# A change to a kernel

A Trainium2 kernel in raw Bass. Each change is traced through the code before it is run; then its result is given, and at the end why.

## The inputs

From the reference program:

~~~python
kernel_name = 'mk_flamingo_gated_d2_seqx_r4_414dc5'
~~~

The reference program's inputs, by name, type and shape:

~~~text
x: float32 [8, 112, 256]
ctx_768: float32 [8, 375, 192]
g_xattn: float32 [2]
g_ffn: float32 [2]
L0_xattn_Wq: float32 [256, 256]
L0_xattn_bq: float32 [256]
L0_xattn_Wk: float32 [192, 256]
L0_xattn_bk: float32 [256]
L0_xattn_Wv: float32 [192, 256]
L0_xattn_bv: float32 [256]
L0_xattn_Wo: float32 [256, 256]
L0_xattn_bo: float32 [256]
L0_ffn_ln_gamma: float32 [256]
L0_ffn_ln_beta: float32 [256]
L0_ffn_abel_w: float32 [256, 256]
L0_ffn_abel_b: float32 [256]
L0_ffn_moe_gate_w: float32 [256, 8]
L0_ffn_moe_gate_b: float32 [8]
L0_ffn_ew1: float32 [8, 256, 512]
L0_ffn_eb1: float32 [8, 512]
L0_ffn_ew2: float32 [8, 512, 256]
L0_ffn_eb2: float32 [8, 256]
L0_ffn_gens: float32 [3, 256, 256]
L0_ffn_gc_w: float32 [512, 1]
L0_ffn_gc_b: float32 [1]
L1_xattn_Wq: float32 [256, 1024]
L1_xattn_Wk: float32 [192, 1024]
L1_xattn_Wv: float32 [192, 1024]
L1_xattn_Wo: float32 [1024, 256]
L1_xattn_bo: float32 [256]
L1_xattn_q_down: float32 [256, 32]
L1_xattn_q_up: float32 [32, 1024]
L1_xattn_q_alpha: float32 [1]
L1_xattn_k_down: float32 [192, 32]
L1_xattn_k_up: float32 [32, 1024]
L1_xattn_k_alpha: float32 [1]
L1_xattn_v_down: float32 [192, 32]
L1_xattn_v_up: float32 [32, 1024]
L1_xattn_v_alpha: float32 [1]
L1_xattn_o_down: float32 [1024, 32]
L1_xattn_o_up: float32 [32, 256]
L1_xattn_o_alpha: float32 [1]
L1_xattn_Wk_ipa: float32 [192, 1024]
L1_xattn_Wv_ipa: float32 [192, 1024]
L1_ffn_Wg_s: float32 [512, 256]
L1_ffn_Wu_s: float32 [512, 256]
L1_ffn_Wd_s: float32 [256, 512]
L1_ffn_Wg: float32 [8, 512, 256]
L1_ffn_Wu: float32 [8, 512, 256]
L1_ffn_Wd: float32 [8, 256, 512]
L1_ffn_Wr: float32 [8, 256]
L1_ffn_rb: float32 [8]
~~~

## The kernel

This version passes the check below. Parts that the changes do not touch are left out, as marked.

~~~python
from contextlib import ExitStack
import concourse.bass as bass
from concourse import mybir
F32 = mybir.dt.float32
F16 = mybir.dt.float16
U32 = mybir.dt.uint32
ALU = mybir.AluOpType
ACT = mybir.ActivationFunctionType
AX = mybir.AxisListType
B, S, C = 8, 112, 256
KV, CKV = 375, 192
H = 16
K2 = CKV - 128
CHUNK = 125
NCH = KV // CHUNK
T = B * S
HT = T // 2
E = 8
FF = 512
NM = FF // 128
# ... lines 21 to 24 left out
ORG = KV - IPA
RANK = 32
# ... lines 27 to 36 left out
ROWS = _at
PA0 = {"Wq": (0, C), "Wo": (2 * C, C), "abel": (4 * C, C), "gate": (6 * C, E), "router1": (6 * C + 2 * E, E)}
PA0_N = 6 * C + 4 * E
# ... lines 40 to 42 left out
STAGES, CHUNK_N = 3, 2048
# ... lines 44 to 52 left out
FIRST_LAYER = 48
# ... lines 54 to 57 left out
class Layer:
    def __init__(self, index, dim):
# ... lines 60 to 67 left out
        self.keys = KV if index == 0 else ORG
# ... lines 69 to 85 left out
        for n, u in enumerate(self.front):
            self.steps[at[n]].append(("front", u))
        for n, u in enumerate(self.out):
            self.steps[out_at[n]].append(("out", u))
    def units(self, kinds):
        n, found = 0, []
        for h in range(H):
            for kind, u in self.steps[h]:
                if kind in kinds:
                    found.append((h, kind, u, n))
# ... lines 96 to 99 left out
def build(nc, a, out):
    ctx = ExitStack()
    with ctx:
# ... lines 103 to 111 left out
        cT = sb("cT", [128, 2, 2, B * KV], F16)
        ST = sb("ST", [128, 2, STAGE_N])
        W0 = sb("W0", [128, 2, PA0_N], F16)
        WKV0 = sb("WKV0", [128, 4, 2 * C], F16)
        RW = sb("RW", [1, 2, ROWS], F16)
# ... lines 117 to 121 left out
        flat = ST[:, :, :].rearrange("p a n -> p (a n)")
        P_ = flat[0:S, 0:4 * KV].rearrange("p (a j n) -> p a j n", a=2, j=2)
        OB = flat[0:S, 1504:1504 + 1024]
        PT = flat[0:CHUNK, 2528:2528 + 4 * NCH * S].bitcast(F16)\
            .rearrange("p (a j q n) -> p a j q n", a=2, j=2, q=2)
        OT = flat[:, 3872:3872 + 8 * S].bitcast(F16).rearrange("p (t q n) -> p q t n", q=2, t=8)
        SC = flat[0:S, 4100:4100 + 4 * KV].rearrange("p (a j n) -> p a j n", a=2, j=2)
        qu = flat[:, 5600:5600 + 4 * S].bitcast(F16).rearrange("p (a q t n) -> p a q t n", a=2, q=2, t=2)
# ... lines 130 to 141 left out
        lora_s = sb("lora_s", [128, 4])
        gc_b = sb("gc_b", [S, 1])
# ... lines 144 to 146 left out
        router_bias = sb("router_bias", [S, 2, E])
# ... lines 148 to 153 left out
        gam = sb("gam", [S, 4, C])
        b1 = sb("b1", [128, E, NM])
# ... lines 156 to 160 left out
        eb2 = sb("eb2", [E, 2, C], F16)
        zz = sb("zz", [S, 3, B])
        SP2 = ctx.enter_context(nc.psum_tensor("sp", [128, 2, 512], F32))
# ... lines 164 to 170 left out
        rows_dram = [nc.dram_tensor(f"rows{l}", [T + SLOTS, C], F32).ap() for l in range(2)]
# ... lines 172 to 178 left out
        def factors(home):
            return home.rearrange("p (q g k n) -> p q g k n", q=2, g=3, k=2)
# ... lines 181 to 187 left out
        W1F = W1[:, :, :].rearrange("p q n -> p (q n)")
        cF = cT[:, :, :, :].rearrange("p q k n -> p (q k n)")
        BLK = E * PIECE
        EARLY = [(cF, 0, 0, 2), (W1F[:, 0:BLK], 0, 2, 1), (W1F[:, 2 * BLK:3 * BLK], 0, 3, 1)]
        LATE = [(W1F[:, BLK:2 * BLK], 0, 4, 1), (W1F[:, 3 * BLK:4 * BLK], 0, 5, 1), (KT, 1, 0, 3), (VF, 1, 3, 3)]
        block_of = {}
        for home, q, c, n in EARLY + LATE:
            for j in range(n):
                block_of[q, c + j] = home[:, j * BLK:(j + 1) * BLK]
        HOMES0 = [(W1F, 0, 0, 4), (KT, 1, 0, 3), (VF, 1, 3, 1)]
        block0_of = {}
        for home, q, c, n in HOMES0:
            for j in range(n):
                block0_of[q, c + j] = home[:, j * BLK:(j + 1) * BLK]
# ... lines 202 to 214 left out
        old0 = [W0[:, q, 0:1024] for q in range(2)]
# ... lines 216 to 218 left out
        second0 = flat[0:S, 0:B * C].rearrange("p (b n) -> p b n", b=B)
# ... lines 220 to 237 left out
        where = rs(580, 16 * E).rearrange("p (n e) -> p n e", n=16)
# ... lines 239 to 253 left out
        table_homes = [(high1.bitcast(F16), W0[:, 0, :]), (qflat, qflat[:, 2736:3744])]
        sel = sb("sel", [E * NM, NM, NT])
        def w0(name, q, k):
            o, n = PA0[name]
            return W0[:, q, o + k * n:o + (k + 1) * n]
        def row(name, q):
            o, n = ROW[name]
            return RW[0:1, q, o:o + n]
        def bc(ap, shape):
            return ap.broadcast_to(shape)
        names = """x_in small_in ident_set ones_col const_set ones_set below_set eyes_set
            tanh_done lora_scale
            merge_mm merge_added merge_hi merge_lo w1_in chunk_hi chunk_lo
            ln_stats ln_aggr ln_small ln_sqrt ln_norm ln_tmm ln_thi ln_tlo
            cut_up cut_hi cut_lo zero_set zero_out rank_set rank_cleared oh_set rank_mm rank owner_set table table_mm table_set
# ... lines 269 to 275 left out
        s["chunk_in"] = [sem(f"chunk_in{i}") for i in range(STAGES)]
# ... lines 277 to 281 left out
            s[n] = sem(n)
        for n in "e_mm e_hi e_lo e_f e_in".split():
            s[n] = sem(n)
        layers = [Layer(0, 16), Layer(1, 64)]
        V0 = VF[:, 0:4 * NCH * H * 17].bitcast(F32).rearrange("p (a c h d) -> p a c h d", a=2, c=NCH, h=H)
        PT0 = flat[0:CHUNK, 2528:2528 + 4 * NCH * S].rearrange("p (a j n) -> p a j n", a=2, j=2)
# ... lines 288 to 308 stand in the diff
        LORA_CHUNKS = len(lora_parts)
        chunks1 = []
        for j, (c0, w, dst) in enumerate(lora_parts):
            rows = slice(2 * RANK, 3 * RANK) if j < 2 else slice(RANK, 2 * RANK)
            chunks1.append((3 * RANK, w, a["lora"][:, c0:c0 + w], dst, [(rows, 0, w, dst[rows, :])], []))
        def context_cut(dst, j):
            hi = dst[:, 0, j * 2048:(j + 1) * 2048]
            return hi, [(slice(0, 128), 0, 1024, dst[:, 1, j * 2048:j * 2048 + 1024]),
                        (slice(K2, 128), 1024, 1024, hi[K2:128, 1024:2048])]
        for j, name in enumerate(("ki", "vi")):
            chunks1.append((128, 2048, a["w1" + name], *context_cut(WI1, j), []))
        chunks = chunks0 + chunks1
        F0 = len(chunks0)
        def staged(n, c0, w):
# ... lines 323 to 337 stand in the diff
            if name == "o":
                return [(j * C, LO["od"][:, (c0 // C + j) * 128:(c0 // C + j + 1) * 128], LO["ou"]) for j in range(2)]
            return [(0, LO[name + "d"][:, c0 // 1024 * 128:(c0 // 1024 + 1) * 128],
                     LO[name + "u"][:, c0 % 1024:c0 % 1024 + 512])]
        def merge_homes(h):
            c = slice(h * 1024, (h + 1) * 1024)
# ... lines 344 to 347 left out
        for h in range(8):
            merge_stores[h % 2].append(merge_stores[h % 2][-1] + len(merge_homes(h)))
        def merge_product(pe, p):
            if p == 0:
                pe.wait_ge(s["chunk_lo"], F0 + LORA_CHUNKS)
# ... lines 353 to 357 left out
        def merge_add(dve, p):
# ... lines 359 to 365 left out
            dve.scalar_tensor_tensor(x, pb[5][:, :], lora_s[:, p // 4:p // 4 + 1], x, ALU.mult, ALU.add)\
# ... lines 367 to 372 left out
        def merge_lo(dve, h):
            dve.wait_ge(s["merge_hi"], h + 1)
            hi, lo = merge_cut[h % 2]
            rows = slice(0, 128)
            if h in (3, 5):
                rows, lo = slice(K2, 128), hi
            dve.scalar_tensor_tensor(lo[rows], merge_at[h % 2][rows], WS, hi[rows], ALU.mult, ALU.subtract)\
# ... lines 380 to 385 left out
        def merge_store(sp, h):
            sp.wait_ge(s["merge_lo"], h + 1)
            for part, home in merge_homes(h):
                sp.dma_start(home, part).then_inc(s["merge_out"][h % 2], 16)
# ... lines 390 to 402 left out
        def cut_hi(act, n):
            rows, cols, src, hi, lo, lora = chunks[n]
            chunk_arrived(act, n)
            act.activation(hi, staged(n, 0, cols), ACT.Copy,
                           scale=WS if n not in plain else 1.0).then_inc(s["chunk_hi"], 1)
        def lo_pieces(n):
            rows, cols, src, hi, lo, lora = chunks[n]
            return lo if isinstance(lo, list) else [(slice(0, rows), 0, cols, lo)]
        def cut_lo(dve, n, j):
            part, c0, w, dst = lo_pieces(n)[j]
            if j == 0:
                dve.wait_ge(s["chunk_hi"], n + 1)
            x = dve.scalar_tensor_tensor(dst, staged(n, c0, w)[part], WS if n not in plain else 1.0,
                                         chunks[n][3][part, c0:c0 + w], ALU.mult, ALU.subtract)
            if j == len(lo_pieces(n)) - 1:
                x.then_inc(s["chunk_lo"], 1)
        def chunks_vector(dve, first, last):
            for n in range(first, last):
                for j in range(len(lo_pieces(n))):
                    cut_lo(dve, n, j)
# ... lines 423 to 429 stand in the diff
        def norm_vector(dve, r, src, dst):
            st_, ag_, sm_, nn_ = s["ln_stats"], s["ln_aggr"], s["ln_small"], s["ln_norm"]
            use = FREE_NORM[r]
            if use:
                dve.wait_ge(nn_, B * use)
            for b in range(B):
# ... lines 436 to 441 left out
            reciprocal_root(dve, SMALL0[use] + 1, SQRT0[use] + 1, 1, slice(0, B))
# ... lines 443 to 463 left out
        EDGE_PARTS = (slice(0, B - 1), slice(B - 1, B))
# ... lines 465 to 489 left out
        def edge_centre(dve, first, last):
            for b in range(first, last):
                dve.scalar_tensor_tensor(Z[:, b, :], X[:, b, :], mv[:, b, 0:1], gam[:, 0, :], ALU.subtract, ALU.mult)\
                   .then_inc(s["ffn_rest"], 1)
        def edge_twice(dve, first, last):
            for b in range(first, last):
                dve.wait_ge(s["ffn_rest"], b + 1)
                dve.scalar_tensor_tensor(Z[:, b, :], Z[:, b, :], lnc[:, 6, 1, b:b + 1], gam[:, 1, :], ALU.mult, ALU.add)\
                   .then_inc(s["ln_norm"], 1)
        def edge_once(dve, first, last, done):
            for b in range(first, last):
# ... lines 501 to 503 left out
        def edge_turn_at(l, n):
            ks, b0, w = EDGE_TURNS[n]
            i, bank, cols = TURN0[1 + 3 * l] + n, pb[n % 4], slice(b0 * S, (b0 + w) * S)
# ... lines 507 to 562 left out
        def counts(L):
            F, U = len(L.front), len(L.front) + len(L.out)
            hiF = sum(acts(u) for u in L.front)
            hiU = hiF + sum(acts(u) for u in L.out)
            return F, U, hiF, hiU
        def unit_numbers(L, where, bv, bs):
            F, U, hiF, hiU = counts(L)
            if where == "first":
                kinds, n0, s0, h0 = ("front",), F, F, hiF
            elif where == "last":
# ... lines 573 to 578 left out
            for h, kind, u, n in L.units(kinds):
                found.append((h, kind, u, n0 + n, s0 + n, h0 + done))
                done += acts(u)
            return found
        def prologue_units(L):
            found, done = [], 0
            for n, u in enumerate(L.front):
                found.append((0, "front", u, n, n, done))
                done += acts(u)
            return found
        def tail_units(L):
# ... lines 590 to 592 left out
            for n, u in enumerate(L.out):
                found.append((0, "out", u, n0 + n, n0 + n, h0 + done))
# ... lines 595 to 609 left out
        def context_products(w, j, cols, tokens):
            if w is WKV0:
                at = [w[:, n, j * C:(j + 1) * C][:, cols] for n in range(4)]
            else:
                first, second = (w[:, q, j * 2048:(j + 1) * 2048] for q in range(2))
                at = [first[:, 0:1024][:, cols], first[:, 1024:2048][:, cols], first[:, 1024:2048][:, cols],
# ... lines 616 to 618 left out
        def attention_tensor(pe, L):
# ... lines 620 to 627 left out
            def unit(kind, u, n, ns, bv, bs, behind=1):
# ... lines 629 to 644 left out
                elif u[0] == "k":
                    pairs = context_products(kv, kj, slice(u[1] * 128, (u[1] + 1) * 128),
                                             lambda q, k: cT[:, q, k, bass.ds(bv * KV, L.keys)])
                    for i, (w, c) in enumerate(pairs):
                        mm = pe.matmul(bank[:, 0:L.keys], w, c, start=(i == 0), stop=(i == 4))
                elif u[0] in ("v", "w"):
                    m = min(CHUNK, L.keys - u[1] * CHUNK)
                    pairs = context_products(kv, kj + 1, slice(u[2] * L.vw, (u[2] + 1) * L.vw),
                                             lambda q, k: cT[:, q, k, bass.ds(bv * KV + u[1] * CHUNK, m)])
                    for i, (w, c) in enumerate(pairs):
                        mm = pe.matmul(bank[0:m, 0:L.vw], c, w, start=(i == 0), stop=(i == 4))
                elif u[0] == "i":
# ... lines 657 to 662 left out
                elif u[0] == "t":
                    if u[1] == 0:
                        pe.wait_ge(s[f"o_rd{l}"], (bv + 1) * L.groups)
                    for j in range(L.qt):
                        c0 = (u[1] * 4 + j) * 128
                        mm = pe.transpose(bank[:, j * S:(j + 1) * S], OB[:, c0:c0 + 128], identf[0:S, 0:S])
# ... lines 669 to 678 left out
            def scores(bv, bs, p):
# ... lines 680 to 686 left out
                for n, (qa, qb) in enumerate(PARTS):
                    for j, h in enumerate(L.pairs[p]):
                        if l == 0:
                            t, r = h // 8, slice(0, 128)
                            q = qz[:, bs % 2, qa, h, :]
                        else:
                            t, r = h // 2, slice(64 * (h % 2), 64 * (h % 2) + 64)
# ... lines 694 to 730 left out
            def batch(where, bv, bs):
                todo = unit_numbers(L, where, bv, bs)
                at = {u: ns for _, kind, u, n, ns, _ in todo if kind == "out"}
                behind = at[L.out[-1]] - at[L.out[-2]] if at else 1
                for p in range(NP):
# ... lines 736 to 743 left out
                    elif bs:
# ... lines 745 to 749 left out
                    if p < NP - 1:
                        scores(bv, bs, p + 1)
                    elif where != "last":
                        scores(bv + 1, bs + 1, 0)
            for _, kind, u, n, ns, _ in prologue_units(L):
# ... lines 755 to 760 stand in the diff
                batch("middle", b + 1, 2)
            batch("last", B - 1, B - 1)
            turn(B * NP - 1, B * NP - 1)
            weigh(B - 1, B - 1, NP - 2)
            weigh(B - 1, B - 1, NP - 1)
# ... lines 766 to 775 left out
        def q_cuts(L, u, bs):
            for side in range(2):
                r = slice(64 * side, 64 * side + 64)
                h0 = 8 * u[1] + side
                yield (r, lambda q, r=r, h0=h0: qz[r, bs % 2, q, h0:h0 + 7:2, :])
        def attention_scalar(act, L):
            l = L.index
            g_mm, g_hi = s[f"g_mm{l}"], s[f"g_hi{l}"]
            def unit(kind, u, n, ns, bv, bs):
# ... lines 785 to 791 left out
                elif u[0] == "q":
# ... lines 793 to 797 left out
                elif u[0] == "k":
                    act.activation(kT[bs % 2][0][:, u[1], 0:L.keys], bank[:, 0:L.keys], ACT.Copy,
                                   scale=1.0 / WS).then_inc(g_hi, 1)
                elif u[0] == "v":
# ... lines 802 to 835 left out
            def batch(where, bv, bs):
                todo = unit_numbers(L, where, bv, bs)
                for p in range(NP):
                    if bs or p >= 1:
                        hi(bv * NP + p - 1, bs * NP + p - 1)
                    for j in range(2):
                        exps(bv, bs, p, j)
                        for hh, kind, u, n, ns, nh in todo:
                            if hh == 2 * p + j:
                                d = 1 if kind == "front" else -1
# ... lines 846 to 851 stand in the diff
                    ipa_exp(0, 0)
            batch("first", 0, 0)
            with act.Fori(0, (B - 2) // 2) as r:
                b = r * 2 + 1
                batch("middle", b, 1)
                batch("middle", b + 1, 2)
# ... lines 858 to 870 left out
        def attention_vector(dve, L):
# ... lines 872 to 877 left out
            def unit(kind, u, n, ns, nh, bv, bs):
# ... lines 879 to 887 left out
                elif u[0] == "q":
# ... lines 889 to 891 left out
                elif u[0] == "k":
                    x = dve.scalar_tensor_tensor(kT[bs % 2][1][:, u[1], 0:L.keys], bank[:, 0:L.keys], 1.0 / WS,
                                                 kT[bs % 2][0][:, u[1], 0:L.keys], *step)
                elif u[0] == "v":
                    m = min(CHUNK, L.keys - u[1] * CHUNK)
                    c = slice(u[2] * 512, u[2] * 512 + L.vw)
                    x = dve.scalar_tensor_tensor(V[0:m, bs % 2, 1, u[1], c], bank[0:m, 0:L.vw], 1.0 / WS,
                                                 V[0:m, bs % 2, 0, u[1], c], *step)
                elif u[0] == "w":
# ... lines 901 to 903 left out
                elif u[0] == "t":
                    t = slice(u[1] * L.qt, (u[1] + 1) * L.qt)
# ... lines 906 to 909 left out
                elif u[0] == "o":
# ... lines 911 to 959 left out
            def normalise(bv, bs, g):
                group, gs = bv * L.groups + g, bs * L.groups + g
                heads = slice(g * L.grouped, (g + 1) * L.grouped)
# ... lines 963 to 976 left out
            def batch(where, bv, bs):
                todo = unit_numbers(L, where, bv, bs)
                for p in range(NP):
# ... lines 980 to 982 left out
                    for j in range(2):
# ... lines 984 to 987 left out
                                if u[0] == "i":
                                    ipa_rest(bv + d, bs + d)
                        for g in range(L.groups) if j == 0 else ():
                            at = (g + 1) * L.grouped // 2 - 1 + NORM_LAG
                            if at == p:
# ... lines 993 to 998 stand in the diff
                        for b in ((), (0, 1), (2,), (3,), (4,), (5,), (), ())[p]:
                            edge_stats(dve, l, b)
                        if p == NP - 2 + (l == 0):
                            dve.wait_ge(g_free, TAIL)
                            edge_stats(dve, l, B - 2)
# ... lines 1004 to 1008 left out
            batch("first", 0, 0)
# ... lines 1010 to 1045 left out
        def piece_gpsimd(pool, n, part):
# ... lines 1047 to 1050 left out
            elif part == 1:
# ... lines 1052 to 1054 left out
                pool.tensor_copy(hi, whole).then_inc(s["cut_hi"], 1)
            else:
                pool.wait_ge(s["cut_hi"], n + 1)
                pool.tensor_tensor(lo, whole, hi, ALU.subtract).then_inc(s["cut_lo"], 1)
# ... lines 1059 to 1064 left out
        def piece_fetch(sp, n):
            if n >= 2:
                sp.wait_ge(s["cut_lo"], n - 1)
            sp.dma_start(cut_in[:, n % 2, :], piece_homes(n)[0]).then_inc(s["piece_in"][n % 2], 16)
        def piece_store(sp, n):
            sp.wait_ge(s["cut_lo"], n + 1)
            sp.dma_start(piece_homes(n)[1], cut_out[:, n % 2, :, :]).then_inc(s["piece_out"][n % 2], 16)
        def pieces_stored(eng, n):
            for parity in range(2):
                eng.wait_ge(s["piece_out"][parity], 16 * ((n + 1 - parity) // 2))
# ... lines 1075 to 1086 left out
        def weights0_sync(sp, homes, e):
            for home, q, c, n in homes:
                dst = home[:, 0:n * BLK].rearrange("p (c m) -> p c m", c=n)[:, :, e * PIECE:(e + 1) * PIECE]
                sp.dma_start(dst, cut0_dram[e, :, q, c:c + n, :]).then_inc(s["routed_in"][0], 16)
        def attention_gpsimd(pool, L):
# ... lines 1092 to 1108 left out
            def divide(bv, g):
                group = bv * L.groups + g
                heads = slice(g * L.grouped, (g + 1) * L.grouped)
# ... lines 1112 to 1116 left out
            def patches(bv, bs):
                pool.wait_ge(s["ipa_pn1"], bv + 1)
                for p in range(NP):
                    i, st = bv * NP + p, bs * NP + p
                    pool.wait_ge(s["exp_done1"], 2 * i + 2)
                    pool.tensor_tensor(P_[:, st % 2, :, ORG:KV], pn[:, bs % 2, 2 * p:2 * p + 2, :],
# ... lines 1123 to 1126 left out
                    elif p > NORM_LAG and (p - NORM_LAG) % 2:
# ... lines 1128 to 1133 left out
        def attention_sync(sp, L):
# ... lines 1135 to 1141 left out
            first = FIRST_LAYER
            for n in range(first, first + 2):
                piece_fetch(sp, n)
            for b in range(B):
                if b + 1 < B:
                    tokens(b + 1)
                for n in range(first, CUTS):
                    if (3 * (n - first) + 2) * B // (3 * (CUTS - first)) == b:
# ... lines 1150 to 1152 left out
        cI = [[cT[:, q, k, :].rearrange("p (b n) -> p b n", b=B)[:, :, ORG:KV] for k in range(2)] for q in range(2)]
        vi_sb = flat[0:B * IPA, 4800:5312].bitcast(F16)
        vi_sb2 = flat[0:B * IPA, 5312:5824].bitcast(F16)
# ... lines 1156 to 1163 left out
        def ipa_tensor(pe):
            for t in range(8):
                pairs = context_products(WI1, 0, slice(t * 128, (t + 1) * 128), lambda q, k: ci_sb[:, q, k, :])
# ... lines 1167 to 1169 left out
            for w in range(2):
                pairs = context_products(WI1, 1, slice(w * 512, (w + 1) * 512), lambda q, k: ci_sb[:, q, k, :])
# ... lines 1172 to 1195 left out
        def router_tensor(pe, l, part):
            name, (b0, b1) = ("router1" if l else "gate"), ROUTED[part]
            pe.wait_ge(s["ln_tlo"], TURN0[1 + 3 * l] + (2, 4, 5)[part])
            for b in range(b0, b1):
# ... lines 1200 to 1207 left out
        def logits_vector(dve, l, part, done):
            b0, b1 = ((0, B - 1), (B - 1, B))[part]
            dve.wait_ge(s[f"rt_mm_{l}"], part + 1)
            dve.scalar_tensor_tensor(lg[:, b0:b1, :],
                                     router_bank(b0)[0:S, b0 * E:b1 * E].rearrange("p (b e) -> p b e", b=b1 - b0),
                                     1.0 / WS, bc(router_bias[:, l:l + 1, :], [S, b1 - b0, E]), ALU.mult, ALU.add)\
               .then_inc(done, 1)
        def router_scalar(act, l):
# ... lines 1216 to 1219 left out
            for part, (b0, b1) in enumerate(((0, B - 1), (B - 1, B))):
                act.wait_ge(s["ffn_rest"], B + part + 1)
                act.activation(lg[:, b0:b1, :], lg[:, b0:b1, :], ACT.Sigmoid).then_inc(s["rt_lg_1"], 1)
# ... lines 1223 to 1250 left out
        def rows(t):
# ... lines 1252 to 1282 left out
        def route_vector(dve, l):
# ... lines 1284 to 1289 left out
            for part, (b0, b1) in enumerate(((0, B - 1), (B - 1, B))):
                logits_vector(dve, l, part, s["ffn_rest"] if l else s["rt_lg_0"])
                dve.wait_ge(s[f"rt_lg_{l}"], part + 1)
                for b in range(b0, b1):
                    dve.max(m8[:, b, :], lg[:, b, :]).then_inc(s[f"rt_m8_{l}"], 1)
                for b in range(b0, b1):
# ... lines 1296 to 1328 left out
            dve.scalar_tensor_tensor(where, bc(base.unsqueeze(1), [S, 16, E]), float(SLOTS),
# ... lines 1330 to 1333 left out
            dve.tensor_tensor(where, where, oh16[:, 0:16, :], ALU.mult).then_inc(done, 1)
            dve.wait_ge(done, d0 + 6)
            dve.tensor_reduce(slot, where, AX.X, ALU.add).then_inc(done, 1)
# ... lines 1337 to 1366 left out
        def table_parts(l):
            home, values = table_homes[l]
            chosen = home[0:S, 0:16 * SLOTS].rearrange("p (n m) -> p n m", n=16)
            at_least = home[0:S, 2048:2048 + 16 * (NT + 1)].rearrange("p (n i) -> p n i", n=16)
            in_tile = home[0:S, 2400:2400 + 16 * NT].rearrange("p (n i) -> p n i", n=16)
            return chosen, at_least, in_tile, values[0:S, 0:3 * 16 * NT].rearrange("p (v n i) -> p v n i", v=3, n=16)
        def table_vector(dve, l, first, last):
# ... lines 1374 to 1378 left out
            for step in range(first, last):
# ... lines 1380 to 1385 left out
                elif step == 1:
                    dve.wait_ge(tab, d + 1)
                    x = dve.tensor_tensor(in_tile, at_least[:, :, 0:NT], at_least[:, :, 1:NT + 1], ALU.subtract)
                elif step == 2:
                    x = dve.tensor_reduce(tile_no[:, :], at_least[:, :, 1:NT + 1], AX.X, ALU.add)
                elif step == 3:
                    x = dve.tensor_copy(weight_hi[:, :], weights)
                elif step == 4:
                    dve.wait_ge(tab, d + 4)
                    x = dve.tensor_tensor(weight_rest[:, :], weights, weight_hi[:, :], ALU.subtract)
                elif step == 5:
                    dve.wait_ge(tab, d + 5)
                    x = dve.tensor_scalar(weight_lo[:, :], weight_rest[:, :], WLOW, None, ALU.mult)
                elif step == 6:
                    x = dve.scalar_tensor_tensor(place[:, :], tile_no[:, :], -float(SLOTS), slot, ALU.mult, ALU.add)
                elif step in (7, 8, 9):
# ... lines 1402 to 1404 left out
                else:
                    dve.wait_ge(tab, d + 7)
                    n = slice(8 * (step - 10), 8 * (step - 9))
# ... lines 1408 to 1462 left out
        def bias_tensor(pe):
            pe.transpose(pb[0][0:E * NM, 0:128], b1[:, :, :].rearrange("p e m -> p (e m)"), identf[:, :])\
# ... lines 1465 to 1474 left out
        def tiles0_tensor(pe):
# ... lines 1476 to 1501 left out
            def down(i):
# ... lines 1503 to 1506 left out
                for q in range(2):
                    if i == 0 and q == 0:
                        pe.wait_ge(s["sel_set"], 4)
                    pe.matmul(dst, bc(sel16[:, i:i + 1], [E, SLOTS]), eb2[:, q, :], start=(q == 0), stop=False)
# ... lines 1511 to 1541 left out
        def tiles0_scalar(act):
# ... lines 1543 to 1553 left out
            for i in range(NT + 1):
# ... lines 1555 to 1568 left out
                if i < LORA_CHUNKS:
                    cut_hi(act, F0 + i)
                for h in HIGHS[i]:
                    merge_hi(act, h)
        def tiles0_vector(dve):
            for i in range(2):
                cut_x0_vector(dve, i)
            for i in range(NT + 1):
# ... lines 1577 to 1588 left out
                if i < LORA_CHUNKS:
                    cut_lo(dve, F0 + i, 0)
# ... lines 1591 to 1594 left out
        def tiles0_sync(sp):
            sp.wait_ge(s["chunk_lo"], F0 + LORA_CHUNKS)
# ... lines 1597 to 1603 left out
        def tiles_tensor(pe):
            owner_of = {}
            def weight(t, q, c, c0, n):
                if not routed(t):
                    return SW[:, q, c, c0:c0 + n]
                return block_of[q, c][:, bass.ds(owner_of[t] * PIECE + c0, n)]
# ... lines 1610 to 1612 left out
            def up(t):
# ... lines 1614 to 1623 left out
                for part, (banks, done) in enumerate(((GATE, s["gate_mm"]), (UP, s["up_mm2"]))):
                    i = 0
                    for k in range(2):
                        for qa, qb in PARTS:
                            mm = pe.matmul(banks[t % 2][0:rows(t), :], tokens(t, qa, k),
# ... lines 1629 to 1631 left out
            def turn_h(t):
# ... lines 1633 to 1635 left out
                for m in range(NM):
                    mm = pe.transpose(HB2[:, m * SLOTS:m * SLOTS + rows(t)], hfs[0:rows(t), t % 2, m * 128:(m + 1) * 128],
                                      identf[0:rows(t), 0:rows(t)])
# ... lines 1639 to 1645 left out
            def down(t):
# ... lines 1647 to 1649 left out
                elif t >= 2:
                    pe.wait_ge(s["y_rd"], NT + shared_until(t - 2))
                i = 0
                for k in range(NM):
                    for qa, qb in PARTS:
                        mm = pe.matmul(YB[t % 2][0:rows(t), 0:C], hTs[:, t % 2, qa, k, 0:rows(t)],
# ... lines 1656 to 1673 left out
        def tiles_scalar(act):
            def cut_h(t):
# ... lines 1676 to 1678 left out
                act.activation(hTs[:, t % 2, 0, :, 0:rows(t)],
                               HB2[:, :].rearrange("p (k n) -> p k n", k=NM)[:, :, 0:rows(t)], ACT.Copy)\
# ... lines 1681 to 1696 left out
            for t in range(STEPS + 2):
                if t < STEPS:
# ... lines 1699 to 1701 left out
                    act.activation(sgs[0:rows(t), t % 2, :], GATE[t % 2][0:rows(t), :], ACT.Silu, scale=1.0 / WS)\
# ... lines 1703 to 1709 left out
        def weigh_gate_vector(dve, t):
# ... lines 1711 to 1714 left out
            dve.scalar_tensor_tensor(hfs[0:rows(t), t % 2, :], UP[t % 2][0:rows(t), :], HS / WS,
                                     sgs[0:rows(t), t % 2, :], ALU.mult, ALU.mult).then_inc(s["h_f"], 1)
        def tiles_vector(dve):
            for t in range(STEPS + 2):
                if 1 <= t < STEPS:
                    weigh_gate_vector(dve, t)
                if 1 <= t <= STEPS:
                    u = t - 1
                    dve.wait_ge(s["h_hi"], NT + u + 1)
                    dve.scalar_tensor_tensor(hTs[:, u % 2, 1, :, 0:rows(u)],
                                             HB2[:, :].rearrange("p (k n) -> p k n", k=NM)[:, :, 0:rows(u)], 1.0,
                                             hTs[:, u % 2, 0, :, 0:rows(u)], ALU.mult, ALU.subtract)\
# ... lines 1727 to 1748 left out
        def combine_vector(dve, pair):
            two = slice(2 * pair, 2 * pair + 2)
# ... lines 1751 to 1757 left out
        def weights_sync(sp, homes):
            for home, q, c, n in homes:
                for e in range(E):
                    dst = home[:, 0:n * BLK].rearrange("p (c m) -> p c m", c=n)[:, :, e * PIECE:(e + 1) * PIECE]
                    sp.dma_start(dst, cut_dram[e + 1, :, q, c:c + n, :]).then_inc(s["routed_in"][1], 16)
        def tiles_sync(sp):
# ... lines 1764 to 1776 left out
            for pair in range(4):
                sp.wait_ge(s["ffn"], FFN0 + 2 * pair + 2)
                two = slice(2 * pair, 2 * pair + 2)
# ... lines 1780 to 1793 left out
        def expm_tensor(pe, units):
            for n in units:
# ... lines 1796 to 1802 left out
                elif HORNER <= n < HORNER + 3:
                    pe.wait_ge(s["e_lo"], 4 + HORNER)
                elif n >= 2:
# ... lines 1806 to 1813 left out
                else:
                    left = BT if kind == "horner" else RT
                    right = 2 if kind == "pair" else g
                    for m in range(2):
                        i = 0
                        for k in range(2):
                            if kind == "horner" and k == 1:
                                c0 = m * 256 + m * 128
                                pe.matmul(bank[:, c0:c0 + 128], eyes[:, 0, :], eyes[:, t - 1, :],
# ... lines 1823 to 1836 left out
        def expm_scalar(act, units):
            for n in units:
# ... lines 1839 to 1843 left out
                if n in (25, 29):
                    cut_hi(act, F0 + LORA_CHUNKS + (n - 25) // 4)
# ... lines 1846 to 1869 left out
        def expm_vector(dve, units):
            for n in units:
# ... lines 1872 to 1883 left out
                if n in (28, 31, 34):
                    cut_lo(dve, F0 + LORA_CHUNKS + (n - 28) // 6, (n - 28) // 3 % 2)
# ... lines 1886 to 1891 left out
        def back_sum_vector(dve, g):
            dve.wait_ge(s["sum_in"][g], 32)
            half = slice(4 * g, 4 * g + 4)
# ... lines 1895 to 1909 left out
        def gate_abel_vector(dve):
            dve.tensor_tensor(gam[:, 2, :], gam[:, 2, :], gam[:, 3, :], ALU.add).then_inc(s["mix"], 1)
            dve.wait_ge(s["mix"], 1)
            dve.wait_ge(s["f_act_0"], B)
            for b in range(B):
                if b >= 2:
                    dve.wait_ge(s["mix"], 1 + b - 2 + 1)
                dve.tensor_tensor_reduce(junk[:, b % 2, :], AB[:, b, :], gam[:, 2, :], 1.0, 0.0, ALU.mult,
# ... lines 1918 to 1926 left out
        def mix_scalar(act):
            act.wait_ge(s["mix"], 2 * B + 4)
            act.activation(zz[:, 1, :], zz[:, 0, :], ACT.Sigmoid, bias=gc_b[:, 0:1], scale=1.0)\
               .then_inc(s["f_act_0"], 1)
        def mix_vector(dve):
            done = B + 3
            def gate(b):
# ... lines 1934 to 1936 left out
                dve.tensor_tensor_reduce(junk[:, b % 2, :], Z[:, b, :], gam[:, 3, :], 1.0, 0.0, ALU.mult,
# ... lines 1938 to 1951 left out
            for b in range(B):
                dve.scalar_tensor_tensor(X[:, b, :], Z[:, b, :], zz[:, 2, b:b + 1], X[:, b, :], ALU.mult,
                                         ALU.add).then_inc(s["ffn"], 1)
        FFN0 = B + B
        G_ALL = [2 * counts(L)[0] + (B - 2) * counts(L)[1] + 2 * len(L.out) for L in layers]
        block = ctx.enter_context(nc.Block())
# ... lines 1958 to 1972 stand in the diff
            pieces_sync(sp)
            sp.wait_ge(s["g_free0"], G_ALL[0])
            sp.dma_start(GT.rearrange("p g n -> p (g n)"), a["gens"][0, :, :]).then_inc(s["e_in"], 16)
            sp.dma_start(RF.rearrange("p g k n -> p (g k n)"), a["gens"][1, :, :]).then_inc(s["e_in"], 16)
            for e in range(E):
                weights0_sync(sp, HOMES0[1:], e)
            sp.wait_ge(s["rows_out"], 16)
            chunks_sync(sp, F0, F0 + LORA_CHUNKS)
# ... lines 1981 to 1989 left out
            chunks_sync(sp, F0 + LORA_CHUNKS, NC1)
# ... lines 1991 to 2003 left out
        def _(pool):
            pool.memset(cT[K2:128, 1, 1, :], 1.0).then_inc(s["below_set"], 1)
# ... lines 2006 to 2025 left out
            pool.memset(cT[K2:128, 1, 1, :], 0.0).then_inc(s["below_set"], 1)
            pool.wait_ge(s["below_set"], 2)
            rows_gpsimd(pool, 0)
            pool.wait_ge(s["ffn"], FFN0)
            pool.memset(qflat, 0.0).then_inc(s["const_set"], 1)
            attention_gpsimd(pool, layers[1])
            rows_gpsimd(pool, 1)
# ... lines 2033 to 2042 stand in the diff
            expm_first_scalar(act)
            router_scalar(act, 0)
            act.wait_ge(s["e_lo"], 1)
            abel_scalar(act)
            for n in range(HEAD):
                expm_scalar(act, [n])
# ... lines 2049 to 2059 left out
            router_scalar(act, 1)
            tiles_scalar(act)
        @block.vector
        def _(dve):
            dve.memset(ones16[:, :], 1.0).then_inc(s["ones_set"], 1)
            dve.memset(zero16[:, :], 0.0).then_inc(s["ones_set"], 1)
# ... lines 2066 to 2076 stand in the diff
            attention_vector(dve, layers[0])
            earlier_vector(dve)
            expm_first_vector(dve)
            route_vector(dve, 0)
            table_vector(dve, 0, 0, TABLE)
            eyes_vector(dve)
# ... lines 2083 to 2093 left out
            cut_lo(dve, F0 + LORA_CHUNKS + 1, 1)
# ... lines 2095 to 2099 left out
            dve.wait_ge(s["const_set"], 1)
            attention_vector(dve, layers[1])
            route_vector(dve, 1)
            tiles_vector(dve)
        @block.tensor
        def _(pe):
# ... lines 2106 to 2112 stand in the diff
            attention_tensor(pe, layers[0])
            router_tensor(pe, 0, 0)
            edge_turn_tensor(pe, 0, 4)
            for part in range(1, 3):
                router_tensor(pe, 0, part)
            abel_tensor(pe)
# ... lines 2119 to 2125 left out
            pe.wait_ge(s["chunk_lo"], NC1)
# ... lines 2127 to 2139 left out
def _layout(inputs, np):
    i = {k: np.asarray(v) for k, v in inputs.items()}
    f = np.float32
    def tiles(w, rows):
        n = w.shape[0] // rows
        return w.reshape(n, rows, -1).transpose(1, 0, 2).reshape(rows, -1)
    def context(w):
        return np.concatenate([w[0:128], np.concatenate([w[128:], w[128:]])], 1)
    def kv0():
        w = np.concatenate([i["L0_xattn_Wk"], i["L0_xattn_Wv"]], 1)
        below = np.zeros((128 - K2, 2 * C), f)
        below[0] = below[32] = np.concatenate([i["L0_xattn_bk"], i["L0_xattn_bv"]])
        return np.concatenate([context(w), np.concatenate([w[128:], below])], 1)
# ... lines 2153 to 2155 left out
    ctxT = i["ctx_768"].reshape(B * KV, CKV).T
    out = {
        "x": i["x"],
        "ctxT": np.stack([ctxT[0:128], np.concatenate([ctxT[128:], ctxT[128:]])]),
        "pa0": np.concatenate([tiles(w, 128) for w in (i["L0_xattn_Wq"], i["L0_xattn_Wo"], i["L0_ffn_abel_w"],
                                                       i["L0_ffn_moe_gate_w"], i["L1_ffn_Wr"].T)], 1),
        "kv0": kv0(),
        "rows": np.concatenate([i["L0_xattn_bq"], i["L0_xattn_bo"], i["L0_ffn_abel_b"], i["L0_ffn_moe_gate_b"],
                                i["L1_xattn_bo"], i["L1_ffn_rb"]])[None, :],
        "gates": np.stack([i["g_xattn"][0], i["g_ffn"][0], i["g_xattn"][1], i["g_ffn"][1]]),
        "alphas": np.concatenate([i["L1_xattn_q_alpha"], i["L1_xattn_k_alpha"], i["L1_xattn_v_alpha"],
                                  i["L1_xattn_o_alpha"]]),
        "vecs": np.stack([i["L0_ffn_ln_gamma"], i["L0_ffn_ln_beta"], i["L0_ffn_gc_w"][0:C, 0],
                          i["L0_ffn_gc_w"][C:, 0]]),
        "eb1": i["L0_ffn_eb1"].reshape(E, NM, 128).transpose(2, 0, 1),
        "gc_b": i["L0_ffn_gc_b"],
        "eb2": i["L0_ffn_eb2"],
# ... lines 2173 to 2182 left out
        "w1k": context(i["L1_xattn_Wk"]),
        "w1v": context(i["L1_xattn_Wv"]),
        "w1o": tiles(i["L1_xattn_Wo"], 128),
        "w1ki": context(i["L1_xattn_Wk_ipa"]),
        "w1vi": context(i["L1_xattn_Wv_ipa"]),
# ... lines 2188 to 2200 left out
~~~

## The check

Each version is built for the chip and then run in the instruction-level simulator with its race detector on. The run must end, and the outputs must be finite and agree with the reference within bounds. A version can fail by a data race, a semaphore race, a deadlock, NaN or inf, wrong values, a read of memory that it has not written, or a refusal by the build. The simulator fills memory that was never written with NaN and refuses most reads of bytes that still belong to an earlier tile.

## Change 1, to the kernel above

~~~diff
--- before.py
+++ after.py
@@ -288,21 +288,28 @@
         LDH = [ST[0:3 * RANK, j, 0:1536].bitcast(F16) for j in range(2)]
         LO = {"qd": LDH[0][:, 0:256], "kd": LDH[0][:, 256:512], "vd": LDH[0][:, 512:768], "od": LDH[0][:, 768:1792],
               "qu": LDH[0][:, 1792:2816], "ku": LDH[1][:, 0:1024], "vu": LDH[1][:, 1024:2048], "ou": LDH[1][:, 2048:2304]}
-        chunks0 = [
-            (128, PA0_N, a["pa0"], W0[:, 0, :], W0[:, 1, :], []),
+        def context(k, g):
+            c0, c1 = g * 4 * KV, (g + 1) * 4 * KV
+            low = slice(0, K2 if k else 128)
+            return (128, 4 * KV, a["ctxT"][k, :, c0:c1], cT[:, 0, k, c0:c1],
+                    [(low, 0, 4 * KV, cT[low, 1, k, c0:c1])], [])
+        def weights0(c0, c1):
+            return (128, c1 - c0, a["pa0"][:, c0:c1], W0[:, 0, c0:c1], W0[:, 1, c0:c1], [])
+        def rows0(c0, c1):
+            return (1, c1 - c0, a["rows"][:, c0:c1], RW[:, 0, c0:c1], RW[:, 1, c0:c1], [])
+        early = [
+            weights0(0, 2 * C),
             (128, 6 * C, a["kv0"], WKV0[:, 0:3, :].rearrange("p a n -> p (a n)"),
              [(slice(0, 128), 0, 2 * C, WKV0[:, 3, :]),
               (slice(K2, 128), 2 * C, 2 * C, WKV0[K2:128, 1, :]),
               (slice(K2 + 32, K2 + 33), 4 * C, 2 * C, WKV0[K2 + 32:K2 + 33, 2, :])], []),
-            (1, ROWS, a["rows"], RW[:, 0, :], RW[:, 1, :], []),
-            (E, C, a["eb2"], eb2[:, 0, :], eb2[:, 1, :], []),
+            rows0(0, C), context(0, 0), context(1, 0),
         ]
-        for k in range(2):
-            for g in range(2):
-                c0, c1 = g * 4 * KV, (g + 1) * 4 * KV
-                low = slice(0, K2 if k else 128)
-                chunks0.append((128, 4 * KV, a["ctxT"][k, :, c0:c1], cT[:, 0, k, c0:c1],
-                                [(low, 0, 4 * KV, cT[low, 1, k, c0:c1])], []))
+        late = [weights0(2 * C, PA0_N), rows0(C, ROWS), (E, C, a["eb2"], eb2[:, 0, :], eb2[:, 1, :], []),
+                context(0, 1), context(1, 1)]
+        NE = len(early)
+        group0 = ((0, 1), (1, 2), (1, 2), (2, 2), (2, 2), (0, 4), (0, 4), (0, 4), (1, 4), (1, 4))
+        chunks0 = early + late
         lora_parts = [(0, 768, LDH[0][:, 0:768]), (768, 1024, LDH[0][:, 768:1792]), (1792, 1024, LDH[0][:, 1792:2816]),
                       (2816, 1024, LDH[1][:, 0:1024]), (3840, 1024, LDH[1][:, 1024:2048]),
                       (4864, 256, LDH[1][:, 2048:2304])]
@@ -323,15 +330,25 @@
             if F0 <= n < F0 + LORA_CHUNKS:
                 home = (merge_at[0], merge_at[1], ZF[:, 1024:2048])[(n - F0) % 3]
                 return home[0:chunks[n][0], c0:c0 + w]
-            o = (n % STAGES) * CHUNK_N if n < F0 else (n - F0 - LORA_CHUNKS + 1) * 2048
+            if n < F0:
+                home = flat if n < NE else W1F.bitcast(F32)[:, C:]
+                o = sum(chunk[1] for chunk in (early[:n] if n < NE else late[:n - NE]))
+                return home[0:chunks[n][0], o + c0:o + c0 + w]
+            o = (n - F0 - LORA_CHUNKS + 1) * 2048
             return flat[0:chunks[n][0], o + c0:o + c0 + w]
         def chunks_sync(sp, first, last):
             for n in range(first, last):
-                if n >= STAGES:
+                if n >= F0 + STAGES:
                     sp.wait_ge(s["chunk_lo"], n - STAGES + 1)
-                sp.dma_start(staged(n, 0, chunks[n][1]), chunks[n][2]).then_inc(s["chunk_in"][n % STAGES], 16)
+                elif n >= F0:
+                    sp.wait_ge(s["chunk_lo"], F0)
+                sp.dma_start(staged(n, 0, chunks[n][1]), chunks[n][2]).then_inc(landing(n)[0], 16)
+        def landing(n):
+            if n >= F0:
+                return s["chunk_in"][(n - F0) % STAGES], 16 * (4, 4, 8)[(n - F0) % STAGES] + 16 * ((n - F0) // STAGES + 1)
+            return s["chunk_in"][group0[n][0]], 16 * group0[n][1]
         def chunk_arrived(eng, n):
-            eng.wait_ge(s["chunk_in"][n % STAGES], 16 * (n // STAGES + 1))
+            eng.wait_ge(*landing(n))
         NAMES = "qkvo"
         def factor_pairs(p):
             name, c0 = NAMES[p // 4], p % 4 * 512
@@ -423,7 +440,7 @@
         def chunks_scalar(act, first, last):
             for n in range(first, last):
                 cut_hi(act, n)
-        plain = set(range(4, 8))
+        plain = {n for n in range(F0) if chunks[n][1] == 4 * KV}
         NC0, NC1 = len(chunks0), len(chunks)
         FREE_NORM, EDGE_NORM = {0: 0, 3: 2}, (1, 3)
         SMALL0, SQRT0, TURN0 = (0, 6, 20, 26), (0, 1, 3, 4), (0, 4, 9, 13, 17)
@@ -755,6 +772,8 @@
                 unit(kind, u, n, ns, 0, 0)
             scores(0, 0, 0)
             batch("first", 0, 0)
+            if l == 0:
+                pe.wait_ge(s["chunk_lo"], NC0)
             with pe.Fori(0, (B - 2) // 2) as r:
                 b = r * 2 + 1
                 batch("middle", b, 1)
@@ -846,6 +865,8 @@
                                 unit(kind, u, n, ns, bv + d, bs + d)
                                 if u[0] == "i":
                                     ipa_exp(bv + d, bs + d)
+                    if l == 0 and where == "first" and 1 <= p <= NC0 - NE:
+                        cut_hi(act, NE + p - 1)
             for _, kind, u, n, ns, nh in prologue_units(L):
                 unit(kind, u, n, ns, 0, 0)
                 if u[0] == "i":
@@ -993,6 +1014,8 @@
                                 normalise(bv, bs, g)
                             elif at == p + NP and bs:
                                 normalise(bv - 1, bs - 1, g)
+                    if l == 0 and where == "first" and 2 <= p <= NC0 - NE + 1:
+                        chunks_vector(dve, NE + p - 2, NE + p - 1)
                     if where == "last":
                         if p == 1:
                             dve.wait_ge(g_free, EARLIER)
@@ -1958,15 +1981,21 @@
         @block.sync
         def _(sp):
             sp.dma_start(X[:, :, :], a["x"].rearrange("b s c -> s b c")).then_inc(s["x_in"], 16)
+            chunks_sync(sp, 0, 2)
             sp.dma_start(tg[:, :], a["gates"].partition_broadcast(S)).then_inc(s["small_in"], 16)
-            sp.dma_start(lora_s[:, :], a["alphas"].partition_broadcast(128)).then_inc(s["small_in"], 16)
-            sp.dma_start(gam[:, :, :], a["vecs"].partition_broadcast(S)).then_inc(s["small_in"], 16)
-            sp.dma_start(b1[:, :, :], a["eb1"]).then_inc(s["small_in"], 16)
-            sp.dma_start(gc_b[:, :], a["gc_b"].partition_broadcast(S)).then_inc(s["small_in"], 16)
+            chunks_sync(sp, 2, NE)
+            sp.wait_ge(s["chunk_lo"], 1)
+            chunks_sync(sp, NE, NE + 3)
+            sp.wait_ge(s["chunk_lo"], 3)
+            chunks_sync(sp, NE + 3, NC0)
+            sp.wait_ge(s["chunk_lo"], NE)
+            sp.dma_start(lora_s[:, :], a["alphas"].partition_broadcast(128)).then_inc(s["chunk_in"][2], 16)
+            sp.dma_start(gam[:, :, :], a["vecs"].partition_broadcast(S)).then_inc(s["chunk_in"][2], 16)
+            sp.dma_start(b1[:, :, :], a["eb1"]).then_inc(s["chunk_in"][2], 16)
+            sp.dma_start(gc_b[:, :], a["gc_b"].partition_broadcast(S)).then_inc(s["chunk_in"][2], 16)
             for l, name in enumerate(("gate_b", "rb")):
                 o = ROW[name][0]
-                sp.dma_start(router_bias[:, l, :], a["rows"][0, o:o + E].partition_broadcast(S)).then_inc(s["small_in"], 16)
-            chunks_sync(sp, 0, NC0)
+                sp.dma_start(router_bias[:, l, :], a["rows"][0, o:o + E].partition_broadcast(S)).then_inc(s["chunk_in"][2], 16)
             sp.wait_ge(s["zero_set"], 1)
             for l in range(2):
                 sp.dma_start(rows_dram[l][T:T + SLOTS, :], zeros).then_inc(s["zero_out"], 16)
@@ -2033,10 +2062,11 @@
         @block.scalar
         def _(act):
             norm_scalar(act, 0)
-            act.wait_ge(s["small_in"], 16 * 7)
+            act.wait_ge(s["small_in"], 16)
             act.activation(tg[:, :], tg[:, :], ACT.Tanh).then_inc(s["tanh_done"], 1)
-            chunks_scalar(act, 0, NC0)
+            cut_hi(act, 0)
             turn_scalar(act, 0)
+            chunks_scalar(act, 1, NE)
             attention_scalar(act, layers[0])
             act.wait_ge(s["ln_norm"], B * 2)
             act.dma_start(rows_dram[0][0:T, :].rearrange("(b s) c -> s b c", b=B), Z[:, :, :]).then_inc(s["rows_out"], 16)
@@ -2066,11 +2096,13 @@
             dve.memset(os16[:, :], OS).then_inc(s["ones_set"], 1)
             dve.wait_ge(s["x_in"], 16)
             norm_vector(dve, 0, X, Y)
-            chunks_vector(dve, 0, NC0)
+            cut_lo(dve, 0, 0)
             turn_vector(dve, 0)
+            chunks_vector(dve, 1, NE)
             dve.wait_ge(s["tanh_done"], 1)
             dve.tensor_scalar(tgs[:, 0:1], tg[:, 0:1], 1.0 / WS, None, ALU.mult).then_inc(s["lora_scale"], 1)
             dve.tensor_scalar(tgs[:, 1:2], tg[:, 2:3], 1.0 / (WS * OS), None, ALU.mult).then_inc(s["lora_scale"], 1)
+            dve.wait_ge(s["chunk_in"][2], 16 * 8)
             dve.tensor_scalar(lora_s[:, :], lora_s[:, :], 1.0 / (RANK * WS * WS), None, ALU.mult)\
                .then_inc(s["lora_scale"], 1)
             dve.wait_ge(s["lora_scale"], 3)
@@ -2106,7 +2138,7 @@
             pe.wait_ge(s["ident_set"], 2)
             turn_tensor(pe, 0, Y, halves_of(0))
             pe.wait_ge(s["ln_tlo"], 4)
-            pe.wait_ge(s["chunk_lo"], NC0)
+            pe.wait_ge(s["chunk_lo"], NE)
             pe.wait_ge(s["ones_set"], 3)
             pe.wait_ge(s["below_set"], 1)
             pe.wait_ge(s["ones_col"], 1)
~~~

### Trace

1. Hunks in order.
 - `early`/`late` replace `chunks0`: `W0`, `RW`, `eb2`, `WKV0` and `cT` are cut in a new order, `W0` and `RW` in smaller pieces; `NE` = 5, `F0` = 10.
 - `staged`: early chunks land in `flat`, late ones in `W1F.bitcast(F32)[:, C:]`. `chunks_sync`, `landing` and `chunk_arrived` get new counts on `chunk_in[0..2]`.
 - `plain` is found by width.
 - PE waits `chunk_lo` for `NC0` after layer 0's first batch. ACT and DVE cut the late chunks inside that batch.
 - SP: new issue order; six small loads move from `small_in` to `chunk_in[2]`.
 - ACT: `small_in` 16; chunk 0, turn, then 1 to 4. DVE: the same split, plus a wait for 128 on `chunk_in[2]`. PE: `chunk_lo` for `NE`.

2. Widths. Early: 512, 1536, 256, 1500, 1500, total 5304 columns of `flat`. The old ring's last chunk slot began at 4096 with up to 1500 columns, and `qu` reaches 5600 + 448/2 or more, so the end is inside. Late: 1056, `ROWS`−256, 256, 1500, 1500. The `rows` concatenation gives `ROWS` = 256·4 + 16 = 1040, so 5096 columns, from fp32 column 256 to 5352. `W1F` holds at least four `BLK` slices. `PIECE` is left out; with 512 columns `BLK` is 4096 halves and `W1F` is 8192 fp32 words, which fits.

3. Does `plain` pick the wrong chunks? Widths equal to 1500 occur only for the four contexts, now n = 3, 4, 8, 9. It closes there.

4. Can one `chunk_in` wait be met by another load? Sem 0: n = 0 waits 16; n = 5, 6, 7 are issued after `sp.wait_ge(s["chunk_lo"], 1)`, so chunk 0 was already cut; they wait 64, the full sum of four loads. Sem 1: n = 1, 2 wait 32 together; n = 8, 9 are issued after `chunk_lo` 3 and wait 64. Sem 2: n = 3, 4 wait 32; six small loads come after `chunk_lo` 5 and DVE waits 128 = 16·8. The Trainium skill warns that two DMAs in flight on one semaphore make partial counts meaningless; every wait here is for the full sum of what has been issued on it.

5. LoRA counts: `landing(10)` is 64+16 on sem 0, `landing(11)` 64+16 on sem 1, `landing(12)` 128+16 on sem 2. Those loads follow `chunk_lo` ≥ 10, and DVE passed its 128 wait before cutting chunk 5. For n = 13, `chunk_lo` ≥ 11 frees the home of n = 10. No stray increments.

6. Does the startup hang? SP issues `x`, chunks 0 and 1, `tg`, chunks 2 to 4, then waits `chunk_lo` 1. ACT needs `x` and `tg`, both issued, then cuts 0; DVE follows. `chunk_lo` 3 needs `turn_scalar`/`turn_vector`, fed by PE's `turn_tensor`, which precedes PE's own `chunk_lo` wait. Then 5 arrives and the small loads go out, meeting DVE's 128. No cycle.

7. Late cuts in the first batch. ACT after its p = 1..5 cuts n = 5..9; DVE at p = 2..6 takes n = 5..9 and waits `chunk_hi` 6..10, which ACT posted one pair earlier. `NP` is 8 for 16 heads in pairs, so all five fit. PE's wait for 10 comes after batch("first") was fully issued, so scores for those pairs do not sit behind it. No cycle on the printed lines.

8. Is any late operand read early? `unit_numbers` gives "first" only `("front",)` units: Wq (columns 0 to 511 of `W0`), `WKV0`, bq, and context of batch 1. `Wo`, bo and batches 4 to 7 of `cT` come after PE's `chunk_lo` 10. `W0` and `cT` writes of late chunks use disjoint columns. It closes at the added PE wait.

9. Small operands: `lora_s`, `gam` and `router_bias` are used by DVE after its 128 wait. `gc_b` on ACT follows `mix`, which DVE raises later. `b1` on PE is transposed in a block whose waits are left out. `tg` alone is still counted by `small_in`, and ACT waits 16.

10. `flat` reuse: attention overwrites it only after PE passes `chunk_lo` 5, and by then all early staging was read. Columns 1568 to 2047 and 3584 to 4095 are newly used in the opening phase; other views of `flat` are partly left out.

11. `W1F` reuse: what else writes it during layer 0? `HOMES0 = [(W1F, 0, 0, 4), ...]` makes it the home of layer 0's expert blocks. `weights0_sync` for expert e writes `home[:, c·BLK + e·PIECE ...]`. For e = 0 with `PIECE` 512, blocks 1 and 2 start at halves 4096 and 8192, which are fp32 words 2048 and 4096. The late staging covers words 256 to 5352, so the bytes for e = 0 overlap chunks 6, 7 and 9.

12. When are they loaded? After the `g_free0` wait SP loads only `HOMES0[1:]`, the homes that attention itself occupies. `HOMES0[0]` is therefore loaded elsewhere; the placement of `[1:]` points at `pieces_sync(sp)`, just before that wait, whose body is left out and not touched by the change.

13. What orders such a load after the late cuts? SP's program before `pieces_sync` now waits `chunk_lo` for 1, 3 and `NE` = 5, then `zero_set`. It never waits for 10 before `chunks_sync(sp, F0, ...)`, which is later. `piece_store` waits `cut_lo`, raised by GpSimd from `piece_in`; the printed piece code carries no `chunk_lo`. Chunks 5 to 9 are read by ACT and DVE up to p = 6 of batch 0. In the old code nothing was staged in `W1F`, so no such wait was needed.

14. Could same-queue order save it? Both the late chunk load and the weight load are issued by SP, but the Trainium skill's DMA page states that DMAs through the same engine are not ordered, and that the author's only ordering is the completion semaphore. Besides, the conflict is with ACT's and DVE's reads, on other engines. The offset `[:, C:]` spares only the first 256 words, not the expert blocks.

15. Forecast. Counts, group waits, first-batch order and operand arrival close. The open place is `W1F`: expert weights loaded there during layer 0 would be unordered with the late chunks' readers, since SP holds only `chunk_lo` ≥ 5. The load's exact line is left out, so this is probable rather than certain. A data race is the leading forecast.

Verdict before the run: it fails with a data race (chance of passing: 42 in 100).

### Result

The version passed the check. It also gave the right result on a Trainium2 chip.

## Why change 1 passed

A near version failed with a semaphore race:

~~~text
SemaphoreRace: DVE (I-3559) waits for semaphore $194 chunk_in2 >= 96, which can be met by SP (I-67) (incremented it to 48), SP (I-68) (incremented it to 64), SP (I-69) (incremented it to 80), SP (I-70) (incremented it to 96) and also by SP (I-69) (incremented it to 80), SP (I-70) (incremented it to 96), SP (I-71) (incremented it to 112), SP (I-72) (incremented it to 128): on hardware the wait may pass after either.
~~~

From that version to this one:

~~~diff
--- before.py
+++ after.py
@@ -2103,5 +2103,5 @@
             dve.tensor_scalar(tgs[:, 0:1], tg[:, 0:1], 1.0 / WS, None, ALU.mult).then_inc(s["lora_scale"], 1)
             dve.tensor_scalar(tgs[:, 1:2], tg[:, 2:3], 1.0 / (WS * OS), None, ALU.mult).then_inc(s["lora_scale"], 1)
-            dve.wait_ge(s["chunk_in"][2], 16 * 6)
+            dve.wait_ge(s["chunk_in"][2], 16 * 8)
             dve.tensor_scalar(lora_s[:, :], lora_s[:, :], 1.0 / (RANK * WS * WS), None, ALU.mult)\
                .then_inc(s["lora_scale"], 1)
~~~

The easiest place to break was the semaphore shared by six small loads. `chunk_in[2]` already stands at 32 when they start. Chunks 3 and 4 wait for `(2, 2)`, and SP passes `sp.wait_ge(s["chunk_lo"], NE)` before it issues the first small load. Six loads of 16 bring the total to 128, and DVE waits `16 * 8` before it scales `lora_s`, so only the full sum lets it pass.

The near version waited `16 * 6`, which is 96, that is 32 plus any four of the six. Its message names I-67 to I-70 as one set that meets it and I-69 to I-72 as another. The second set leaves out I-67 and I-68. I-67 brings the count from 32 to 48, so it is the first of the six in issue order, the `alphas` load, and `lora_s` could be scaled before it landed. The rule, from the message and from the Trainium skill's DMA page, is that loads in flight on one semaphore cannot be told apart below their full count.

The later LoRA chunks keep to this: `landing` starts from `(4, 4, 8)` increments on the three semaphores, the totals already issued, and those loads wait for `chunk_lo` `F0` first.

The trace in hindsight. Step 13 went wrong, and step 15 built the forecast on it. Step 13 said "SP's program before `pieces_sync` now waits `chunk_lo` for 1, 3 and `NE` = 5, then `zero_set`", which the printed lines bear out, but it took the absence of another `chunk_lo` wait in the printed lines as proof that none orders the `W1F` load. Neither a `W1F` load during the first batch nor its missing order is shown. The printed `weights0_sync(sp, HOMES0[1:], e)` fills only the other homes, and step 12 guessed the rest into `pieces_sync`. Without a printed pair of accesses, the suspicion should have stayed open and not become the leading forecast. The passing run found no race there; what orders it is not in the printed lines. Step 11 also rests on a `PIECE` of 512 that is not printed.

Steps 4 and 5 counted the semaphores correctly and closed the place where the near version failed. The printed waits, 64, 64 and 128 for all loads issued, pointed to a pass.

To carry over. When loads are moved onto a semaphore that others already use, add up every increment issued on it before the wait, and require that the wait counts each of them, and each later one, that is ordered neither after the wait nor after the increments it counts.
